# Second step of the fused DLRM tower in raw Bass: one-hot and feature-copy work shared between Scalar and Vector, a PE warm-up, and reordered loads and tile schedule

A Trainium2 kernel in raw Bass, reviewed for correctness before it was run.

## The reference

~~~python
import numpy as np
import jax
import jax.numpy as jnp
def _softmax(x, axis=-1):
    return jax.nn.softmax(x, axis=axis)
def _gelu(x):
    return jax.nn.gelu(x, approximate=True)
def _silu(x):
    return jax.nn.silu(x)
def _sigmoid(x):
    return jax.nn.sigmoid(x)
def _layernorm(x, axis=-1, eps=1e-05):
    m = jnp.mean(x, axis=axis, keepdims=True)
    v = jnp.var(x, axis=axis, keepdims=True)
    return (x - m) / jnp.sqrt(v + eps)
def _scatter_add(tgt, idx, src, axis=0):
    return tgt.at[idx].add(src)
def _segment_sum(src, seg, n):
    return jax.ops.segment_sum(src, seg, n)
kernel_name = 'mk_dlrm_tower_d1_rec_r8_40f16d'
def setup_inputs(seed: int=0):
    np.random.seed(seed)
    _w = jnp.asarray
    def _rec_inputs():
        import jax
        import jax.numpy as jnp
        _tk = jax.random.key(seed)
        ids = jnp.stack([jax.random.randint(jax.random.fold_in(_tk, 200 + f), (512,), 0, v, jnp.int32) for f, v in enumerate([1000, 12500, 1250, 1000, 125000, 1250, 12500, 1000, 1000, 1250, 1250, 12500, 1250, 1000, 12500, 1250, 1250, 1000, 12500, 1000, 1250, 1250, 12500, 1250, 12500, 12500])], axis=1)
        tbl_0 = 0.05 * jax.random.normal(jax.random.fold_in(_tk, 500 + 0), (1000, 128), jnp.float32)
        tbl_1 = 0.05 * jax.random.normal(jax.random.fold_in(_tk, 500 + 1), (12500, 128), jnp.float32)
        tbl_2 = 0.05 * jax.random.normal(jax.random.fold_in(_tk, 500 + 2), (1250, 128), jnp.float32)
        tbl_3 = 0.05 * jax.random.normal(jax.random.fold_in(_tk, 500 + 3), (1000, 128), jnp.float32)
        tbl_4 = 0.05 * jax.random.normal(jax.random.fold_in(_tk, 500 + 4), (125000, 128), jnp.float32)
        tbl_5 = 0.05 * jax.random.normal(jax.random.fold_in(_tk, 500 + 5), (1250, 128), jnp.float32)
        tbl_6 = 0.05 * jax.random.normal(jax.random.fold_in(_tk, 500 + 6), (12500, 128), jnp.float32)
        tbl_7 = 0.05 * jax.random.normal(jax.random.fold_in(_tk, 500 + 7), (1000, 128), jnp.float32)
        tbl_8 = 0.05 * jax.random.normal(jax.random.fold_in(_tk, 500 + 8), (1000, 128), jnp.float32)
        tbl_9 = 0.05 * jax.random.normal(jax.random.fold_in(_tk, 500 + 9), (1250, 128), jnp.float32)
        tbl_10 = 0.05 * jax.random.normal(jax.random.fold_in(_tk, 500 + 10), (1250, 128), jnp.float32)
        tbl_11 = 0.05 * jax.random.normal(jax.random.fold_in(_tk, 500 + 11), (12500, 128), jnp.float32)
        tbl_12 = 0.05 * jax.random.normal(jax.random.fold_in(_tk, 500 + 12), (1250, 128), jnp.float32)
        tbl_13 = 0.05 * jax.random.normal(jax.random.fold_in(_tk, 500 + 13), (1000, 128), jnp.float32)
        tbl_14 = 0.05 * jax.random.normal(jax.random.fold_in(_tk, 500 + 14), (12500, 128), jnp.float32)
        tbl_15 = 0.05 * jax.random.normal(jax.random.fold_in(_tk, 500 + 15), (1250, 128), jnp.float32)
        tbl_16 = 0.05 * jax.random.normal(jax.random.fold_in(_tk, 500 + 16), (1250, 128), jnp.float32)
        tbl_17 = 0.05 * jax.random.normal(jax.random.fold_in(_tk, 500 + 17), (1000, 128), jnp.float32)
        tbl_18 = 0.05 * jax.random.normal(jax.random.fold_in(_tk, 500 + 18), (12500, 128), jnp.float32)
        tbl_19 = 0.05 * jax.random.normal(jax.random.fold_in(_tk, 500 + 19), (1000, 128), jnp.float32)
        tbl_20 = 0.05 * jax.random.normal(jax.random.fold_in(_tk, 500 + 20), (1250, 128), jnp.float32)
        tbl_21 = 0.05 * jax.random.normal(jax.random.fold_in(_tk, 500 + 21), (1250, 128), jnp.float32)
        tbl_22 = 0.05 * jax.random.normal(jax.random.fold_in(_tk, 500 + 22), (12500, 128), jnp.float32)
        tbl_23 = 0.05 * jax.random.normal(jax.random.fold_in(_tk, 500 + 23), (1250, 128), jnp.float32)
        tbl_24 = 0.05 * jax.random.normal(jax.random.fold_in(_tk, 500 + 24), (12500, 128), jnp.float32)
        tbl_25 = 0.05 * jax.random.normal(jax.random.fold_in(_tk, 500 + 25), (12500, 128), jnp.float32)
        _rk = jax.random.fold_in(_tk, 7)
        r_dense_output = -0.000520686 + 1.00062 * jax.random.normal(jax.random.fold_in(_rk, 101), (512, 128), jnp.float32)
        W_top1 = 0.0405887 * jax.random.normal(jax.random.fold_in(_tk, 801), (607, 512), jnp.float32)
        W_top2 = 0.0441942 * jax.random.normal(jax.random.fold_in(_tk, 802), (512, 256), jnp.float32)
        W_top3 = 0.0625 * jax.random.normal(jax.random.fold_in(_tk, 803), (256, 1), jnp.float32)
        b_top1 = jnp.zeros((512,), jnp.float32)
        b_top2 = jnp.zeros((256,), jnp.float32)
        return (r_dense_output, ids, tbl_0, tbl_1, tbl_2, tbl_3, tbl_4, tbl_5, tbl_6, tbl_7, tbl_8, tbl_9, tbl_10, tbl_11, tbl_12, tbl_13, tbl_14, tbl_15, tbl_16, tbl_17, tbl_18, tbl_19, tbl_20, tbl_21, tbl_22, tbl_23, tbl_24, tbl_25, W_top1, b_top1, W_top2, b_top2, W_top3)
    r_dense_output, ids, tbl_0, tbl_1, tbl_2, tbl_3, tbl_4, tbl_5, tbl_6, tbl_7, tbl_8, tbl_9, tbl_10, tbl_11, tbl_12, tbl_13, tbl_14, tbl_15, tbl_16, tbl_17, tbl_18, tbl_19, tbl_20, tbl_21, tbl_22, tbl_23, tbl_24, tbl_25, W_top1, b_top1, W_top2, b_top2, W_top3 = _rec_inputs()
    def _L0_rec_setup():
        import jax, jax.numpy as jnp
        import numpy as np
        B, NUM_SPARSE, D = (2048, 26, 128)
        key = jax.random.key(seed)
        k1, k2 = jax.random.split(key)
        dense_output = jax.random.normal(k1, (B, D), dtype=jnp.float32)
        embeddings = jax.random.normal(k2, (B, NUM_SPARSE, D), dtype=jnp.float32)
        return {'dense_output': dense_output, 'embeddings': embeddings}
    _L0_rec_all = _L0_rec_setup()
    _L0_rec_in = {k: v for k, v in _L0_rec_all.items() if k in ()}
    del _L0_rec_all
    return {'r_dense_output': r_dense_output, 'ids': ids, 'tbl_0': tbl_0, 'tbl_1': tbl_1, 'tbl_2': tbl_2, 'tbl_3': tbl_3, 'tbl_4': tbl_4, 'tbl_5': tbl_5, 'tbl_6': tbl_6, 'tbl_7': tbl_7, 'tbl_8': tbl_8, 'tbl_9': tbl_9, 'tbl_10': tbl_10, 'tbl_11': tbl_11, 'tbl_12': tbl_12, 'tbl_13': tbl_13, 'tbl_14': tbl_14, 'tbl_15': tbl_15, 'tbl_16': tbl_16, 'tbl_17': tbl_17, 'tbl_18': tbl_18, 'tbl_19': tbl_19, 'tbl_20': tbl_20, 'tbl_21': tbl_21, 'tbl_22': tbl_22, 'tbl_23': tbl_23, 'tbl_24': tbl_24, 'tbl_25': tbl_25, 'W_top1': W_top1, 'b_top1': b_top1, 'W_top2': W_top2, 'b_top2': b_top2, 'W_top3': W_top3}
def reference(r_dense_output, ids, tbl_0, tbl_1, tbl_2, tbl_3, tbl_4, tbl_5, tbl_6, tbl_7, tbl_8, tbl_9, tbl_10, tbl_11, tbl_12, tbl_13, tbl_14, tbl_15, tbl_16, tbl_17, tbl_18, tbl_19, tbl_20, tbl_21, tbl_22, tbl_23, tbl_24, tbl_25, W_top1, b_top1, W_top2, b_top2, W_top3):
    import jax
    import jax.numpy as jnp
    def _L0_rec_ref(dense_output, embeddings):
        import jax, jax.numpy as jnp
        import numpy as np
        B, NUM_SPARSE, D = (2048, 26, 128)
        combined = jnp.concatenate([dense_output[:, None, :], embeddings], axis=1)
        interactions = jnp.einsum('bfd,bgd->bfg', combined, combined)
        F = combined.shape[1]
        iu, ju = jnp.triu_indices(F, k=1)
        interactions_flat = interactions[:, iu, ju]
        return jnp.concatenate([dense_output, interactions_flat], axis=1)
    e = jnp.stack([tbl_0[ids[:, 0]], tbl_1[ids[:, 1]], tbl_2[ids[:, 2]], tbl_3[ids[:, 3]], tbl_4[ids[:, 4]], tbl_5[ids[:, 5]], tbl_6[ids[:, 6]], tbl_7[ids[:, 7]], tbl_8[ids[:, 8]], tbl_9[ids[:, 9]], tbl_10[ids[:, 10]], tbl_11[ids[:, 11]], tbl_12[ids[:, 12]], tbl_13[ids[:, 13]], tbl_14[ids[:, 14]], tbl_15[ids[:, 15]], tbl_16[ids[:, 16]], tbl_17[ids[:, 17]], tbl_18[ids[:, 18]], tbl_19[ids[:, 19]], tbl_20[ids[:, 20]], tbl_21[ids[:, 21]], tbl_22[ids[:, 22]], tbl_23[ids[:, 23]], tbl_24[ids[:, 24]], tbl_25[ids[:, 25]]], axis=1)
    z = _L0_rec_ref(r_dense_output, e)
    z = z.reshape(z.shape[0], -1)
    h = jnp.concatenate([z, r_dense_output], axis=1)
    h = jnp.maximum(h @ W_top1 + b_top1, 0.0)
    h = jnp.maximum(h @ W_top2 + b_top2, 0.0)
    y = h @ W_top3
    return y
_drawn_inputs = setup_inputs
def setup_inputs(seed=0):
    import zlib
    import numpy as np
    out = dict(_drawn_inputs(seed))
    spreads = {'b_top1': (0.0, 0.1), 'b_top2': (0.0, 0.1)}
    factors = {}
    for name, (base, spread) in spreads.items():
        noise = np.random.default_rng([zlib.crc32(name.encode()), seed]).standard_normal(out[name].shape)
        drawn = base * np.exp(spread * noise) if base else spread * noise
        out[name] = jnp.asarray(drawn.astype(out[name].dtype))
    for name, factor in factors.items():
        out[name] = (out[name] * factor).astype(out[name].dtype)
    return out
~~~

## The kernel before

This version passed the check below.

~~~python
from contextlib import ExitStack
import concourse.bass as bass
from concourse import mybir
F32 = mybir.dt.float32
F32R = mybir.dt.float32r
I32 = mybir.dt.int32
ALU = mybir.AluOpType
ACT = mybir.ActivationFunctionType
P = 128
D = 128
BATCH = 512
TILES = BATCH // P
ROWS = [1000, 12500, 1250, 1000, 125000, 1250, 12500, 1000, 1000, 1250, 1250, 12500, 1250, 1000, 12500, 1250, 1250,
        1000, 12500, 1000, 1250, 1250, 12500, 1250, 12500, 12500]
TABLES = len(ROWS)
SLOTS = 32
USED = TABLES + 1
H1, H2 = 512, 256
ONEHOT = [0, 3, 7, 8, 13, 17, 19, 2]
GATHERED = [f for f in range(TABLES) if f not in ONEHOT]
NHOT = len(ONEHOT)
TP = 125
DEPTH = [ROWS[f] // TP for f in ONEHOT]
MAXDEPTH = max(DEPTH)
HOT_BEFORE = [sum(DEPTH[:j]) for j in range(NHOT + 1)]
SLOT_FEATURE = [0] + [1 + f for f in ONEHOT] + [1 + f for f in GATHERED]
QUAD = 4
ROW_UNITS = [range(q, min(q + QUAD, len(GATHERED))) for q in range(0, len(GATHERED), QUAD)]
NU = len(ROW_UNITS)
GROUPS = P // QUAD
CHUNK = 8
CHUNKS = GROUPS // CHUNK
PITCH = 128
GCOLS = USED - 1
PAIRS = USED * (USED - 1) // 2
KT = 3
KP = PAIRS // KT
RAW_RING, SPLIT_RING, IDS_RING, HOT_RING, X_RING = 3, 2, 3, 6, 2
def packed_blocks():
    half, b = 14, 7
    blocks = [((g0, 1, ng), (f0, 0, nf)) for g0, ng, f0, nf in
              [(half, USED - half, 0, half), (b, b, 0, b), (3 * b, USED - 3 * b, half, b)]]
    for r in range(1, b):
        m = sum(1 for i in range(4) if i * b + r < USED)
        blocks.append(((r, b, m), (0, b, r)))
    return blocks
def packed_pairs():
    return [(g0 + i * gs, f0 + i * fs + j)
            for (g0, gs, ng), (f0, fs, nf) in packed_blocks() for i in range(ng) for j in range(nf)]
def schedule():
    hot = [("hot", j, 0) for j in range(NHOT)]
    rows = [[("rows", t, u) for u in range(NU)] for t in range(TILES)]
    steps = hot[:6] + rows[0] + hot[6:] + [("gram", 0, 0)] + rows[1]
    for t in range(TILES):
        if t >= 1:
            steps += [("l2", t - 1, 0)]
        steps += [("pairs", t, 0)]
        if t >= 1:
            steps += [("l3", t - 1, 0)]
        if t + 1 < TILES:
            steps += [("gram", t + 1, 0)]
        steps += [("l1", t, 0)]
        if t + 2 < TILES:
            steps += rows[t + 2]
    steps += [("l2", TILES - 1, 0), ("l3", TILES - 1, 0)]
    return steps
STEPS = schedule()
X_UNITS = [s for s in STEPS if s[0] in ("hot", "rows")]
X_INDEX = {s: n for n, s in enumerate(X_UNITS)}
def x_units_of(t):
    return 1 + max(n for n, (kind, a, _) in enumerate(X_UNITS) if kind == "hot" or a == t)
def build(nc, gather_ids, hot_ids, consts, tables, dense_t, w_dense, w_dense2, w_pairs, b1, w2, b2, w3, out):
    with ExitStack() as ctx:
        def sb(name, shape, dt=F32):
            return ctx.enter_context(nc.sbuf_tensor(name, shape, dt))
        def psum(name, shape, dt=F32):
            return ctx.enter_context(nc.psum_tensor(name, shape, dt))
        def sem(name):
            return ctx.enter_context(nc.semaphore(name))
        idx = sb("idx", [P, TILES, len(GATHERED)], I32)
        cst = sb("cst", [P, P + 2 * MAXDEPTH])
        ident = cst[:, 0:P]
        row_number = {1000: cst[0:TP, P:P + MAXDEPTH], 1250: cst[0:TP, P + MAXDEPTH:P + 2 * MAXDEPTH]}
        rows = sb("rows", [P, TILES, len(GATHERED), D])
        raw = sb("raw", [TP, RAW_RING, MAXDEPTH, D])
        hi = sb("hi", [TP, SPLIT_RING, MAXDEPTH, D], F32R)
        lo = sb("lo", [TP, SPLIT_RING, MAXDEPTH, D], F32R)
        ids_b = sb("ids_b", [TP, IDS_RING, BATCH], I32)
        hot = sb("hot", [TP, HOT_RING, BATCH], F32R)
        dense = sb("dense", [P, BATCH])
        x_t = sb("x_t", [P, BATCH, SLOTS])
        prod = sb("prod", [P, 2, GCOLS, GROUPS])
        PW = 4 * 7 * (SLOTS + 1)
        prod_b = sb("prod_b", [P, PW])
        packed = sb("packed", [P, 2, PAIRS])
        z_t = sb("z_t", [P, KT, P])
        wd = sb("wd", [P, H1])
        wd2 = sb("wd2", [P, H1])
        wds = sb("wds", [P, H1])
        wp = sb("wp", [P, KT, H1])
        w2s = sb("w2s", [P, H1 // P, H2])
        w3s = sb("w3s", [P, H2 // P])
        b2s = sb("b2s", [P, H2 // P])
        h1 = sb("h1", [P, H1])
        h2 = sb("h2", [P, H2])
        y = sb("y", [1, BATCH])
        ps_x = [psum(f"ps_x{i}", [P, BATCH]) for i in range(X_RING)]
        ps_g = [psum(f"ps_g{i}", [P, CHUNK, PITCH]) for i in range(2)]
        ps_l23 = psum("ps_l23", [P, 512])
        ps_l1 = psum("ps_l1", [P, H1])
        idx_in = sem("idx_in")
        cst_in = sem("cst_in")
        raw_in = [sem(f"raw_in{i}") for i in range(RAW_RING)]
        ids_in = [sem(f"ids_in{i}") for i in range(IDS_RING)]
        dense_in = sem("dense_in")
        wd_in = sem("wd_in")
        wp_in = sem("wp_in")
        w2_in = sem("w2_in")
        rows_in = [[sem(f"rows_in{t}_{u}") for u in range(NU)] for t in range(TILES)]
        pad_set = sem("pad_set")
        dense_set = sem("dense_set")
        ones_set = sem("ones_set")
        wd_summed = sem("wd_summed")
        hi_ready = sem("hi_ready")
        lo_ready = sem("lo_ready")
        hot_ready = sem("hot_ready")
        hot_used = sem("hot_used")
        x_ready = sem("x_ready")
        x_copied = sem("x_copied")
        gram_ready = sem("gram_ready")
        gram_copied = sem("gram_copied")
        turned = sem("turned")
        pairs_packed = sem("pairs_packed")
        pairs_turned = sem("pairs_turned")
        z_ready = sem("z_ready")
        l1_ready = sem("l1_ready")
        h1_ready = sem("h1_ready")
        l2_ready = sem("l2_ready")
        h2_ready = sem("h2_ready")
        l3_ready = sem("l3_ready")
        y_ready = sem("y_ready")
        out_done = sem("out_done")
        NBLOCKS = len(packed_blocks())
        block = ctx.enter_context(nc.Block())
        @block.sync
        def _(sp):
            sp.dma_start(idx[:], gather_ids).then_inc(idx_in, 16)
            sp.dma_start(cst[:], consts).then_inc(cst_in, 16)
            for j in range(NHOT):
                if j >= IDS_RING:
                    sp.wait_ge(hot_ready, HOT_BEFORE[j - IDS_RING + 1])
                sp.dma_start(ids_b[:, j % IDS_RING, :],
                             hot_ids[j:j + 1, :].to_broadcast([TP, BATCH])).then_inc(ids_in[j % IDS_RING], 16)
                if j >= RAW_RING:
                    sp.wait_ge(lo_ready, j - RAW_RING + 1)
                sp.dma_start(raw[:, j % RAW_RING, 0:DEPTH[j], :],
                             tables[ONEHOT[j]].rearrange("(p k) d -> p k d", p=TP)).then_inc(raw_in[j % RAW_RING], 16)
                if j == 0:
                    sp.dma_start(dense[:], dense_t).then_inc(dense_in, 16)
                if j == RAW_RING:
                    sp.dma_start(wd[:], w_dense).then_inc(wd_in, 16)
                    sp.dma_start(wd2[:], w_dense2).then_inc(wd_in, 16)
                    sp.dma_start(wp[0:KP, :, :], w_pairs.rearrange("(k p) n -> p k n", p=KP)).then_inc(wp_in, 16)
                    sp.dma_start(wp[KP:KP + 1, KT - 1, :], b1).then_inc(wp_in, 16)
                    sp.dma_start(w2s[:], w2.rearrange("(k p) n -> p k n", p=P)).then_inc(w2_in, 16)
                    sp.dma_start(w3s[:], w3).then_inc(w2_in, 16)
                    sp.dma_start(b2s[:], b2).then_inc(w2_in, 16)
            sp.wait_ge(y_ready, TILES)
            sp.dma_start(out, y[:]).then_inc(out_done, 16)
            sp.wait_ge(out_done, 16)
        @block.gpsimd
        def _(pool):
            pool.wait_ge(idx_in, 16)
            for t in range(TILES):
                for u in range(NU):
                    for g in ROW_UNITS[u]:
                        pool.indirect_dma_start(rows[:, t, g, :], None, tables[GATHERED[g]],
                                                bass.IndirectOffsetOnAxis(idx[:, t, g:g + 1], 0)
                                                ).then_inc(rows_in[t][u], 16)
        @block.tensor
        def _(pe):
            def x_bank(unit):
                n = X_INDEX[unit]
                if n >= X_RING:
                    pe.wait_ge(x_copied, n - X_RING + 1)
                return ps_x[n % X_RING]
            def hot_rows(j):
                bank = x_bank(("hot", j, 0))
                pe.wait_ge(hi_ready, j + 1)
                pe.wait_ge(lo_ready, j + 1)
                for k in range(DEPTH[j]):
                    n = HOT_BEFORE[j] + k
                    pe.wait_ge(hot_ready, n + 1)
                    pe.matmul(bank[:], hi[:, j % SPLIT_RING, k, :], hot[:, n % HOT_RING, :],
                              start=(k == 0), stop=False)
                    last = pe.matmul(bank[:], lo[:, j % SPLIT_RING, k, :], hot[:, n % HOT_RING, :],
                                     start=False, stop=(k == DEPTH[j] - 1))
                    if k < DEPTH[j] - 1:
                        last.then_inc(hot_used, 1)
                    else:
                        last.then_inc(x_ready, 1)
            def gathered_rows(t, u):
                bank = x_bank(("rows", t, u))
                pe.wait_ge(cst_in, 16)
                pe.wait_ge(rows_in[t][u], 16 * len(ROW_UNITS[u]))
                for i, g in enumerate(ROW_UNITS[u]):
                    last = pe.transpose(bank[:, i * P:(i + 1) * P], rows[:, t, g, :], ident)
                last.then_inc(x_ready, 1)
            def gram(t):
                pe.wait_ge(x_copied, x_units_of(t))
                if t == 0:
                    pe.wait_ge(pad_set, 1)
                    pe.wait_ge(dense_set, 1)
                x = x_t[:, t * P:(t + 1) * P, :].rearrange("d (i q) s -> d i q s", q=QUAD)
                for c in range(CHUNKS):
                    n = t * CHUNKS + c
                    if n >= 2:
                        pe.wait_ge(gram_copied, QUAD * (n - 1))
                    for i in range(CHUNK):
                        last = pe.matmul(ps_g[n % 2][:, i, 0:QUAD * GCOLS],
                                         x[:, c * CHUNK + i, :, :].rearrange("d q s -> d (q s)"),
                                         x[:, c * CHUNK + i, :, 1:USED], start=True, stop=True)
                    last.then_inc(gram_ready, 1)
            def turn_pairs(t):
                pe.wait_ge(pairs_packed, NBLOCKS * (t + 1))
                if t >= 1:
                    pe.wait_ge(h1_ready, t)
                for k in range(KT):
                    last = pe.transpose(ps_l1[0:KP, k * P:(k + 1) * P], packed[:, t % 2, k * KP:(k + 1) * KP], ident)
                last.then_inc(pairs_turned, 1)
            def layer1(t):
                if t == 0:
                    pe.wait_ge(wd_summed, 1)
                    pe.wait_ge(wp_in, 32)
                    pe.wait_ge(ones_set, 1)
                pe.wait_ge(z_ready, t + 1)
                for n in range(H1 // P):
                    o = ps_l1[:, n * P:(n + 1) * P]
                    pe.matmul(o, wds[:, n * P:(n + 1) * P], dense[:, t * P:(t + 1) * P], start=True, stop=False)
                    for k in range(KT):
                        kp = KP + (k == KT - 1)
                        last = pe.matmul(o, wp[0:kp, k, n * P:(n + 1) * P], z_t[0:kp, k, :],
                                         start=False, stop=(k == KT - 1))
                last.then_inc(l1_ready, 1)
            def layer2(t):
                if t == 0:
                    pe.wait_ge(w2_in, 48)
                else:
                    pe.wait_ge(y_ready, t)
                pe.wait_ge(h1_ready, t + 1)
                for n in range(H2 // P):
                    for k in range(H1 // P):
                        last = pe.matmul(ps_l23[:, n * P:(n + 1) * P], w2s[:, k, n * P:(n + 1) * P],
                                         h1[:, k * P:(k + 1) * P], start=(k == 0), stop=(k == H1 // P - 1))
                last.then_inc(l2_ready, 1)
            def layer3(t):
                pe.wait_ge(h2_ready, (H2 // P) * (t + 1))
                for k in range(H2 // P):
                    last = pe.matmul(ps_l23[0:1, 384:384 + P], w3s[:, k:k + 1], h2[:, k * P:(k + 1) * P],
                                     start=(k == 0), stop=(k == H2 // P - 1))
                last.then_inc(l3_ready, 1)
            for kind, a, u in STEPS:
                if kind == "hot":
                    hot_rows(a)
                elif kind == "rows":
                    gathered_rows(a, u)
                else:
                    {"gram": gram, "pairs": turn_pairs, "l1": layer1, "l2": layer2, "l3": layer3}[kind](a)
        @block.scalar
        def _(act):
            def high_part(j):
                act.wait_ge(raw_in[j % RAW_RING], 16 * (j // RAW_RING + 1))
                if j >= SPLIT_RING:
                    act.wait_ge(x_ready, X_INDEX[("hot", j - SPLIT_RING, 0)] + 1)
                act.activation(hi[:, j % SPLIT_RING, 0:DEPTH[j], :], raw[:, j % RAW_RING, 0:DEPTH[j], :],
                               ACT.Copy).then_inc(hi_ready, 1)
            def copy_x(unit):
                n = X_INDEX[unit]
                kind, a, u = unit
                act.wait_ge(x_ready, n + 1)
                if kind == "hot":
                    act.activation(x_t[:, :, 1 + a], ps_x[n % X_RING][:], ACT.Copy).then_inc(x_copied, 1)
                else:
                    g = ROW_UNITS[u]
                    act.activation(x_t[:, a * P:(a + 1) * P, 1 + NHOT + g[0]:1 + NHOT + g[-1] + 1],
                                   ps_x[n % X_RING][:, 0:len(g) * P].rearrange("d (s b) -> d b s", b=P),
                                   ACT.Copy).then_inc(x_copied, 1)
            def copy_gram(t):
                if t >= 2:
                    act.wait_ge(turned, t - 1)
                for c in range(CHUNKS):
                    n = t * CHUNKS + c
                    act.wait_ge(gram_ready, n + 1)
                    for q in range(QUAD):
                        p = slice(q * SLOTS, (q + 1) * SLOTS)
                        act.activation(prod[p, t % 2, :, c * CHUNK:(c + 1) * CHUNK].rearrange("p g i -> p i g"),
                                       ps_g[n % 2][p, :, q * GCOLS:(q + 1) * GCOLS], ACT.Copy
                                       ).then_inc(gram_copied, 1)
            def relu1(t):
                act.wait_ge(l1_ready, t + 1)
                if t >= 1:
                    act.wait_ge(l2_ready, t)
                act.activation(h1[:], ps_l1[:], ACT.Relu).then_inc(h1_ready, 1)
            def relu2(t):
                act.wait_ge(l2_ready, t + 1)
                if t == 0:
                    act.wait_ge(w2_in, 48)
                if t >= 1:
                    act.wait_ge(l3_ready, t)
                for n in range(H2 // P):
                    act.activation(h2[:, n * P:(n + 1) * P], ps_l23[:, n * P:(n + 1) * P], ACT.Relu,
                                   bias=b2s[:, n:n + 1]).then_inc(h2_ready, 1)
            high_part(0)
            high_part(1)
            for step in STEPS:
                kind, a, u = step
                if kind in ("hot", "rows"):
                    copy_x(step)
                    if kind == "hot" and a + 2 < NHOT:
                        high_part(a + 2)
                elif kind == "gram":
                    copy_gram(a)
                elif kind == "l1":
                    relu1(a)
                elif kind == "l2":
                    relu2(a)
        @block.vector
        def _(dve):
            def low_part(j):
                dve.wait_ge(hi_ready, j + 1)
                dve.tensor_tensor(lo[:, j % SPLIT_RING, 0:DEPTH[j], :], raw[:, j % RAW_RING, 0:DEPTH[j], :],
                                  hi[:, j % SPLIT_RING, 0:DEPTH[j], :].bitcast(F32),
                                  ALU.subtract).then_inc(lo_ready, 1)
            def one_hot(j):
                dve.wait_ge(ids_in[j % IDS_RING], 16 * (j // IDS_RING + 1))
                for k in range(DEPTH[j]):
                    n = HOT_BEFORE[j] + k
                    m = n - HOT_RING
                    if m >= 0:
                        jm = max(i for i in range(NHOT) if HOT_BEFORE[i] <= m)
                        km = m - HOT_BEFORE[jm]
                        if km < DEPTH[jm] - 1:
                            dve.wait_ge(hot_used, m - jm + 1)
                        else:
                            dve.wait_ge(x_ready, X_INDEX[("hot", jm, 0)] + 1)
                    dve.tensor_scalar(hot[:, n % HOT_RING, :], ids_b[:, j % IDS_RING, :],
                                      row_number[ROWS[ONEHOT[j]]][:, k:k + 1], None,
                                      ALU.is_equal).then_inc(hot_ready, 1)
            def turn_gram(t):
                dve.wait_ge(gram_copied, QUAD * CHUNKS * (t + 1))
                if t >= 1:
                    dve.wait_ge(pairs_packed, NBLOCKS * t)
                dve.transpose(prod_b[:, 0:GCOLS * SLOTS], prod[:, t % 2, :, :].rearrange("p g i -> p (g i)")
                              ).then_inc(turned, 1)
                dve.wait_ge(turned, t + 1)
                if t >= 2:
                    dve.wait_ge(pairs_turned, t - 1)
                at = 0
                for (g0, gs, ng), (f0, fs, nf) in packed_blocks():
                    step = gs * SLOTS + fs
                    first = (g0 - 1) * SLOTS + f0
                    base = first // step * step if step > SLOTS else first - first % SLOTS
                    v = prod_b[:, base:base + ng * step].rearrange("p (m s) -> p m s", s=step)
                    o = packed[:, t % 2, at:at + ng * nf].rearrange("p (m s) -> p m s", s=nf)
                    dve.tensor_copy(o, v[:, :, first - base:first - base + nf]).then_inc(pairs_packed, 1)
                    at += ng * nf
            def copy_z(t):
                dve.wait_ge(pairs_turned, t + 1)
                if t >= 1:
                    dve.wait_ge(l1_ready, t)
                dve.tensor_copy(z_t[0:KP, :, :], ps_l1[0:KP, 0:KT * P].rearrange("p (k b) -> p k b", b=P)
                                ).then_inc(z_ready, 1)
            def copy_y(t):
                dve.wait_ge(l3_ready, t + 1)
                dve.tensor_copy(y[:, t * P:(t + 1) * P], ps_l23[0:1, 384:384 + P]).then_inc(y_ready, 1)
            dve.memset(z_t[96:P, KT - 1, :], 1.0).then_inc(ones_set, 1)
            dve.memset(x_t[:, :, USED:SLOTS], 0.0).then_inc(pad_set, 1)
            dve.wait_ge(cst_in, 16)
            dve.wait_ge(ones_set, 1)
            for j in range(NHOT):
                low_part(j)
                one_hot(j)
                if j == 0:
                    dve.wait_ge(dense_in, 16)
                    dve.tensor_copy(x_t[:, :, 0].rearrange("d (t i q) -> d t i q", t=TILES, q=QUAD),
                                    dense[:].rearrange("d (t q i) -> d t i q", t=TILES, q=QUAD)
                                    ).then_inc(dense_set, 1)
            dve.wait_ge(wd_in, 32)
            dve.tensor_tensor(wds[:], wd[:], wd2[:], ALU.add).then_inc(wd_summed, 1)
            for kind, a, _ in STEPS:
                if kind == "gram":
                    turn_gram(a)
                elif kind == "pairs":
                    copy_z(a)
                elif kind == "l3":
                    copy_y(a)
def kernel(**inputs):
    import numpy as np
    import concourse.bacc as bacc
    from concourse import mybir as mb
    from concourse.bass_utils import run_bass_kernel_spmd as run
    nc = bacc.Bacc("TRN2", target_bir_lowering=False, num_devices=1)
    ids = np.ascontiguousarray(inputs["ids"])
    w1 = np.ascontiguousarray(inputs["W_top1"])
    number = {}
    for f in range(USED):
        for g in range(f + 1, USED):
            number[f, g] = D + len(number)
    order = [number[tuple(sorted((SLOT_FEATURE[g], SLOT_FEATURE[f])))] for g, f in packed_pairs()]
    consts = np.zeros((P, P + 2 * MAXDEPTH), np.float32)
    consts[:, 0:P] = np.eye(P, dtype=np.float32)
    for i, depth in enumerate((8, 10)):
        for p in range(TP):
            for k in range(depth):
                consts[p, P + i * MAXDEPTH + k] = p * depth + k
    placed = ids.reshape(TILES, QUAD, GROUPS, TABLES).transpose(0, 2, 1, 3).reshape(BATCH, TABLES)
    data = {
        "gather_ids": placed[:, GATHERED].reshape(TILES, P, len(GATHERED)).transpose(1, 0, 2),
        "hot_ids": placed[:, ONEHOT].T,
        "consts": consts,
        "dense_t": np.asarray(inputs["r_dense_output"]).T,
        "w_dense": w1[0:D],
        "w_dense2": w1[D + PAIRS:],
        "w_pairs": w1[order],
        "b1": np.asarray(inputs["b_top1"]).reshape(1, H1),
        "w2": inputs["W_top2"],
        "b2": np.asarray(inputs["b_top2"]).reshape(H2 // P, P).T,
        "w3": np.asarray(inputs["W_top3"]).reshape(H2 // P, P).T,
    }
    for f in range(TABLES):
        data[f"tbl_{f}"] = inputs[f"tbl_{f}"]
    arrays, ap = {}, {}
    for name, a in data.items():
        a = np.ascontiguousarray(a)
        arrays[f"in_{name}"] = a
        ap[name] = nc.dram_tensor(f"in_{name}", a.shape, mb.dt.from_np(a.dtype), kind="ExternalInput").ap()
    o = nc.dram_tensor("out_0", (1, BATCH), mb.dt.float32, kind="ExternalOutput").ap()
    build(nc, ap["gather_ids"], ap["hot_ids"], ap["consts"], [ap[f"tbl_{f}"] for f in range(TABLES)], ap["dense_t"],
          ap["w_dense"], ap["w_dense2"], ap["w_pairs"], ap["b1"], ap["w2"], ap["b2"], ap["w3"], o)
    r = run(nc, [arrays], core_ids=[0])
    return r.results[0]["out_0"].reshape(BATCH, 1)
~~~

## The change

The change balances the engines of the fused lookup, interaction and MLP kernel. ScalarE builds the last one-hot column of every small table as Relu(1 - 2|id - row|), and from unit 15 on VectorE takes every second copy of a transposed feature bank into `x_t`. Ten zero bf16 matmuls warm the PE array while the first loads arrive. Hot and gathered units are interleaved, small constants and weights are loaded in the order of need, and `l2`/`l3` move behind `pairs` and `l1` so the PE waits less.

~~~diff
--- before.py
+++ after.py
@@ -2,8 +2,9 @@
 import concourse.bass as bass
 from concourse import mybir
 F32 = mybir.dt.float32
 F32R = mybir.dt.float32r
+BF16 = mybir.dt.bfloat16
 I32 = mybir.dt.int32
 ALU = mybir.AluOpType
 ACT = mybir.ActivationFunctionType
 P = 128
@@ -20,10 +21,12 @@
 GATHERED = [f for f in range(TABLES) if f not in ONEHOT]
 NHOT = len(ONEHOT)
 TP = 125
 DEPTH = [ROWS[f] // TP for f in ONEHOT]
-MAXDEPTH = max(DEPTH)
-HOT_BEFORE = [sum(DEPTH[:j]) for j in range(NHOT + 1)]
+DEPTHS = (8, 10)
+MAXDEPTH = max(DEPTHS)
+BY_SCALAR = 1
+HOT_BEFORE = [sum(d - BY_SCALAR for d in DEPTH[:j]) for j in range(NHOT + 1)]
 SLOT_FEATURE = [0] + [1 + f for f in ONEHOT] + [1 + f for f in GATHERED]
 QUAD = 4
 ROW_UNITS = [range(q, min(q + QUAD, len(GATHERED))) for q in range(0, len(GATHERED), QUAD)]
 NU = len(ROW_UNITS)
@@ -34,8 +37,9 @@
 GCOLS = USED - 1
 PAIRS = USED * (USED - 1) // 2
 KT = 3
 KP = PAIRS // KT
+WARM_UP = 10
 RAW_RING, SPLIT_RING, IDS_RING, HOT_RING, X_RING = 3, 2, 3, 6, 2
 def packed_blocks():
     half, b = 14, 7
     blocks = [((g0, 1, ng), (f0, 0, nf)) for g0, ng, f0, nf in
@@ -47,27 +51,33 @@
 def packed_pairs():
     return [(g0 + i * gs, f0 + i * fs + j)
             for (g0, gs, ng), (f0, fs, nf) in packed_blocks() for i in range(ng) for j in range(nf)]
 def schedule():
-    hot = [("hot", j, 0) for j in range(NHOT)]
     rows = [[("rows", t, u) for u in range(NU)] for t in range(TILES)]
-    steps = hot[:6] + rows[0] + hot[6:] + [("gram", 0, 0)] + rows[1]
+    early = rows[0] + rows[1][:NHOT - 1 - NU]
+    steps = [("hot", 0, 0)]
+    for j in range(1, NHOT):
+        steps += [("hot", j, 0), early[j - 1]]
+    steps += [("gram", 0, 0)] + rows[1][NHOT - 1 - NU:]
     for t in range(TILES):
+        steps += [("pairs", t, 0)]
         if t >= 1:
             steps += [("l2", t - 1, 0)]
-        steps += [("pairs", t, 0)]
-        if t >= 1:
-            steps += [("l3", t - 1, 0)]
         if t + 1 < TILES:
             steps += [("gram", t + 1, 0)]
         steps += [("l1", t, 0)]
+        if t >= 1:
+            steps += [("l3", t - 1, 0)]
         if t + 2 < TILES:
             steps += rows[t + 2]
     steps += [("l2", TILES - 1, 0), ("l3", TILES - 1, 0)]
     return steps
 STEPS = schedule()
 X_UNITS = [s for s in STEPS if s[0] in ("hot", "rows")]
 X_INDEX = {s: n for n, s in enumerate(X_UNITS)}
+BY_VECTOR = [n >= 2 * NHOT - 1 and n % 2 == 1 for n in range(len(X_UNITS))]
+def copies(n, by_vector):
+    return BY_VECTOR[:n].count(by_vector)
 def x_units_of(t):
     return 1 + max(n for n, (kind, a, _) in enumerate(X_UNITS) if kind == "hot" or a == t)
 def build(nc, gather_ids, hot_ids, consts, tables, dense_t, w_dense, w_dense2, w_pairs, b1, w2, b2, w3, out):
     with ExitStack() as ctx:
@@ -77,17 +87,22 @@
             return ctx.enter_context(nc.psum_tensor(name, shape, dt))
         def sem(name):
             return ctx.enter_context(nc.semaphore(name))
         idx = sb("idx", [P, TILES, len(GATHERED)], I32)
-        cst = sb("cst", [P, P + 2 * MAXDEPTH])
-        ident = cst[:, 0:P]
-        row_number = {1000: cst[0:TP, P:P + MAXDEPTH], 1250: cst[0:TP, P + MAXDEPTH:P + 2 * MAXDEPTH]}
+        ident_s = sb("ident", [P, P])
+        ident = ident_s[:]
+        numbers = sb("numbers", [TP, 4 * MAXDEPTH])
+        row_number, minus_row_number = [
+            {d: numbers[:, (i + s) * MAXDEPTH:(i + s + 1) * MAXDEPTH] for i, d in enumerate(DEPTHS)} for s in (0, 2)]
         rows = sb("rows", [P, TILES, len(GATHERED), D])
         raw = sb("raw", [TP, RAW_RING, MAXDEPTH, D])
         hi = sb("hi", [TP, SPLIT_RING, MAXDEPTH, D], F32R)
         lo = sb("lo", [TP, SPLIT_RING, MAXDEPTH, D], F32R)
         ids_b = sb("ids_b", [TP, IDS_RING, BATCH], I32)
         hot = sb("hot", [TP, HOT_RING, BATCH], F32R)
+        hot_s = sb("hot_s", [TP, 2, BY_SCALAR, BATCH], F32R)
+        distance = sb("distance", [TP, BATCH])
+        zeros = sb("zeros", [P, BATCH // 2])
         dense = sb("dense", [P, BATCH])
         x_t = sb("x_t", [P, BATCH, SLOTS])
         prod = sb("prod", [P, 2, GCOLS, GROUPS])
         PW = 4 * 7 * (SLOTS + 1)
@@ -108,9 +123,10 @@
         ps_g = [psum(f"ps_g{i}", [P, CHUNK, PITCH]) for i in range(2)]
         ps_l23 = psum("ps_l23", [P, 512])
         ps_l1 = psum("ps_l1", [P, H1])
         idx_in = sem("idx_in")
-        cst_in = sem("cst_in")
+        numbers_in = sem("numbers_in")
+        ident_in = sem("ident_in")
         raw_in = [sem(f"raw_in{i}") for i in range(RAW_RING)]
         ids_in = [sem(f"ids_in{i}") for i in range(IDS_RING)]
         dense_in = sem("dense_in")
         wd_in = sem("wd_in")
@@ -124,10 +140,13 @@
         hi_ready = sem("hi_ready")
         lo_ready = sem("lo_ready")
         hot_ready = sem("hot_ready")
         hot_used = sem("hot_used")
+        hot_s_ready = sem("hot_s_ready")
+        distance_ready = sem("distance_ready")
+        zeros_set = sem("zeros_set")
         x_ready = sem("x_ready")
-        x_copied = sem("x_copied")
+        x_copied = {False: sem("x_copied_by_scalar"), True: sem("x_copied_by_vector")}
         gram_ready = sem("gram_ready")
         gram_copied = sem("gram_copied")
         turned = sem("turned")
         pairs_packed = sem("pairs_packed")
@@ -139,26 +158,37 @@
         h2_ready = sem("h2_ready")
         l3_ready = sem("l3_ready")
         y_ready = sem("y_ready")
         out_done = sem("out_done")
+        def x_places(unit):
+            kind, a, u = unit
+            bank = ps_x[X_INDEX[unit] % X_RING]
+            if kind == "hot":
+                return x_t[:, :, 1 + a], bank[:]
+            g = ROW_UNITS[u]
+            return (x_t[:, a * P:(a + 1) * P, 1 + NHOT + g[0]:1 + NHOT + g[-1] + 1],
+                    bank[:, 0:len(g) * P].rearrange("d (s b) -> d b s", b=P))
         NBLOCKS = len(packed_blocks())
         block = ctx.enter_context(nc.Block())
         @block.sync
         def _(sp):
             sp.dma_start(idx[:], gather_ids).then_inc(idx_in, 16)
-            sp.dma_start(cst[:], consts).then_inc(cst_in, 16)
             for j in range(NHOT):
-                if j >= IDS_RING:
-                    sp.wait_ge(hot_ready, HOT_BEFORE[j - IDS_RING + 1])
-                sp.dma_start(ids_b[:, j % IDS_RING, :],
-                             hot_ids[j:j + 1, :].to_broadcast([TP, BATCH])).then_inc(ids_in[j % IDS_RING], 16)
                 if j >= RAW_RING:
                     sp.wait_ge(lo_ready, j - RAW_RING + 1)
                 sp.dma_start(raw[:, j % RAW_RING, 0:DEPTH[j], :],
                              tables[ONEHOT[j]].rearrange("(p k) d -> p k d", p=TP)).then_inc(raw_in[j % RAW_RING], 16)
+                if j >= IDS_RING:
+                    sp.wait_ge(hot_ready, HOT_BEFORE[j - IDS_RING + 1])
+                    sp.wait_ge(hot_s_ready, BY_SCALAR * (j - IDS_RING + 1))
+                sp.dma_start(ids_b[:, j % IDS_RING, :],
+                             hot_ids[j:j + 1, :].to_broadcast([TP, BATCH])).then_inc(ids_in[j % IDS_RING], 16)
                 if j == 0:
+                    sp.dma_start(numbers[:], consts[0:TP, P:]).then_inc(numbers_in, 16)
+                if j == 1:
+                    sp.dma_start(ident_s[:], consts[:, 0:P]).then_inc(ident_in, 16)
                     sp.dma_start(dense[:], dense_t).then_inc(dense_in, 16)
-                if j == RAW_RING:
+                if j == NHOT - 1:
                     sp.dma_start(wd[:], w_dense).then_inc(wd_in, 16)
                     sp.dma_start(wd2[:], w_dense2).then_inc(wd_in, 16)
                     sp.dma_start(wp[0:KP, :, :], w_pairs.rearrange("(k p) n -> p k n", p=KP)).then_inc(wp_in, 16)
                     sp.dma_start(wp[KP:KP + 1, KT - 1, :], b1).then_inc(wp_in, 16)
@@ -181,34 +211,40 @@
         def _(pe):
             def x_bank(unit):
                 n = X_INDEX[unit]
                 if n >= X_RING:
-                    pe.wait_ge(x_copied, n - X_RING + 1)
+                    m = n - X_RING
+                    pe.wait_ge(x_copied[BY_VECTOR[m]], copies(m + 1, BY_VECTOR[m]))
                 return ps_x[n % X_RING]
             def hot_rows(j):
                 bank = x_bank(("hot", j, 0))
                 pe.wait_ge(hi_ready, j + 1)
                 pe.wait_ge(lo_ready, j + 1)
                 for k in range(DEPTH[j]):
-                    n = HOT_BEFORE[j] + k
-                    pe.wait_ge(hot_ready, n + 1)
-                    pe.matmul(bank[:], hi[:, j % SPLIT_RING, k, :], hot[:, n % HOT_RING, :],
-                              start=(k == 0), stop=False)
-                    last = pe.matmul(bank[:], lo[:, j % SPLIT_RING, k, :], hot[:, n % HOT_RING, :],
+                    n, ks = HOT_BEFORE[j] + k, k - (DEPTH[j] - BY_SCALAR)
+                    if ks < 0:
+                        pe.wait_ge(hot_ready, n + 1)
+                        one_hot = hot[:, n % HOT_RING, :]
+                    else:
+                        pe.wait_ge(hot_s_ready, BY_SCALAR * j + ks + 1)
+                        one_hot = hot_s[:, j % 2, ks, :]
+                    pe.matmul(bank[:], hi[:, j % SPLIT_RING, k, :], one_hot, start=(k == 0), stop=False)
+                    last = pe.matmul(bank[:], lo[:, j % SPLIT_RING, k, :], one_hot,
                                      start=False, stop=(k == DEPTH[j] - 1))
-                    if k < DEPTH[j] - 1:
+                    if ks < 0:
                         last.then_inc(hot_used, 1)
-                    else:
-                        last.then_inc(x_ready, 1)
+                last.then_inc(x_ready, 1)
             def gathered_rows(t, u):
                 bank = x_bank(("rows", t, u))
-                pe.wait_ge(cst_in, 16)
+                pe.wait_ge(ident_in, 16)
                 pe.wait_ge(rows_in[t][u], 16 * len(ROW_UNITS[u]))
                 for i, g in enumerate(ROW_UNITS[u]):
                     last = pe.transpose(bank[:, i * P:(i + 1) * P], rows[:, t, g, :], ident)
                 last.then_inc(x_ready, 1)
             def gram(t):
-                pe.wait_ge(x_copied, x_units_of(t))
+                for by_vector in (False, True):
+                    if copies(x_units_of(t), by_vector):
+                        pe.wait_ge(x_copied[by_vector], copies(x_units_of(t), by_vector))
                 if t == 0:
                     pe.wait_ge(pad_set, 1)
                     pe.wait_ge(dense_set, 1)
                 x = x_t[:, t * P:(t + 1) * P, :].rearrange("d (i q) s -> d i q s", q=QUAD)
@@ -258,8 +294,11 @@
                 for k in range(H2 // P):
                     last = pe.matmul(ps_l23[0:1, 384:384 + P], w3s[:, k:k + 1], h2[:, k * P:(k + 1) * P],
                                      start=(k == 0), stop=(k == H2 // P - 1))
                 last.then_inc(l3_ready, 1)
+            pe.wait_ge(zeros_set, 1)
+            for _ in range(WARM_UP):
+                pe.matmul(ps_l1[:], zeros[:].bitcast(BF16)[:, 0:P], zeros[:].bitcast(BF16), start=True, stop=True)
             for kind, a, u in STEPS:
                 if kind == "hot":
                     hot_rows(a)
                 elif kind == "rows":
@@ -273,19 +312,29 @@
                 if j >= SPLIT_RING:
                     act.wait_ge(x_ready, X_INDEX[("hot", j - SPLIT_RING, 0)] + 1)
                 act.activation(hi[:, j % SPLIT_RING, 0:DEPTH[j], :], raw[:, j % RAW_RING, 0:DEPTH[j], :],
                                ACT.Copy).then_inc(hi_ready, 1)
+            def one_hot(j):
+                act.wait_ge(ids_in[j % IDS_RING], 16 * (j // IDS_RING + 1))
+                if j == 0:
+                    act.wait_ge(numbers_in, 16)
+                for ks in range(BY_SCALAR):
+                    k = DEPTH[j] - BY_SCALAR + ks
+                    n = BY_SCALAR * j + ks
+                    if n >= 1:
+                        act.wait_ge(hot_s_ready, n)
+                    act.activation(distance[:], ids_b[:, j % IDS_RING, :], ACT.Abs,
+                                   bias=minus_row_number[DEPTH[j]][:, k:k + 1]).then_inc(distance_ready, 1)
+                    act.wait_ge(distance_ready, n + 1)
+                    act.activation(hot_s[:, j % 2, ks, :], distance[:], ACT.Relu, bias=1.0,
+                                   scale=-2.0).then_inc(hot_s_ready, 1)
             def copy_x(unit):
                 n = X_INDEX[unit]
-                kind, a, u = unit
+                if BY_VECTOR[n]:
+                    return
                 act.wait_ge(x_ready, n + 1)
-                if kind == "hot":
-                    act.activation(x_t[:, :, 1 + a], ps_x[n % X_RING][:], ACT.Copy).then_inc(x_copied, 1)
-                else:
-                    g = ROW_UNITS[u]
-                    act.activation(x_t[:, a * P:(a + 1) * P, 1 + NHOT + g[0]:1 + NHOT + g[-1] + 1],
-                                   ps_x[n % X_RING][:, 0:len(g) * P].rearrange("d (s b) -> d b s", b=P),
-                                   ACT.Copy).then_inc(x_copied, 1)
+                to, bank = x_places(unit)
+                act.activation(to, bank, ACT.Copy).then_inc(x_copied[False], 1)
             def copy_gram(t):
                 if t >= 2:
                     act.wait_ge(turned, t - 1)
                 for c in range(CHUNKS):
@@ -310,15 +359,18 @@
                 for n in range(H2 // P):
                     act.activation(h2[:, n * P:(n + 1) * P], ps_l23[:, n * P:(n + 1) * P], ACT.Relu,
                                    bias=b2s[:, n:n + 1]).then_inc(h2_ready, 1)
             high_part(0)
+            one_hot(0)
             high_part(1)
+            one_hot(1)
             for step in STEPS:
                 kind, a, u = step
                 if kind in ("hot", "rows"):
                     copy_x(step)
                     if kind == "hot" and a + 2 < NHOT:
                         high_part(a + 2)
+                        one_hot(a + 2)
                 elif kind == "gram":
                     copy_gram(a)
                 elif kind == "l1":
                     relu1(a)
@@ -332,20 +384,14 @@
                                   hi[:, j % SPLIT_RING, 0:DEPTH[j], :].bitcast(F32),
                                   ALU.subtract).then_inc(lo_ready, 1)
             def one_hot(j):
                 dve.wait_ge(ids_in[j % IDS_RING], 16 * (j // IDS_RING + 1))
-                for k in range(DEPTH[j]):
+                for k in range(DEPTH[j] - BY_SCALAR):
                     n = HOT_BEFORE[j] + k
-                    m = n - HOT_RING
-                    if m >= 0:
-                        jm = max(i for i in range(NHOT) if HOT_BEFORE[i] <= m)
-                        km = m - HOT_BEFORE[jm]
-                        if km < DEPTH[jm] - 1:
-                            dve.wait_ge(hot_used, m - jm + 1)
-                        else:
-                            dve.wait_ge(x_ready, X_INDEX[("hot", jm, 0)] + 1)
+                    if n >= HOT_RING:
+                        dve.wait_ge(hot_used, n - HOT_RING + 1)
                     dve.tensor_scalar(hot[:, n % HOT_RING, :], ids_b[:, j % IDS_RING, :],
-                                      row_number[ROWS[ONEHOT[j]]][:, k:k + 1], None,
+                                      row_number[DEPTH[j]][:, k:k + 1], None,
                                       ALU.is_equal).then_inc(hot_ready, 1)
             def turn_gram(t):
                 dve.wait_ge(gram_copied, QUAD * CHUNKS * (t + 1))
                 if t >= 1:
@@ -372,11 +418,19 @@
                                 ).then_inc(z_ready, 1)
             def copy_y(t):
                 dve.wait_ge(l3_ready, t + 1)
                 dve.tensor_copy(y[:, t * P:(t + 1) * P], ps_l23[0:1, 384:384 + P]).then_inc(y_ready, 1)
+            def copy_x(unit):
+                n = X_INDEX[unit]
+                if not BY_VECTOR[n]:
+                    return
+                dve.wait_ge(x_ready, n + 1)
+                to, bank = x_places(unit)
+                dve.tensor_copy(to, bank).then_inc(x_copied[True], 1)
+            dve.memset(zeros[:], 0.0).then_inc(zeros_set, 1)
             dve.memset(z_t[96:P, KT - 1, :], 1.0).then_inc(ones_set, 1)
             dve.memset(x_t[:, :, USED:SLOTS], 0.0).then_inc(pad_set, 1)
-            dve.wait_ge(cst_in, 16)
+            dve.wait_ge(numbers_in, 16)
             dve.wait_ge(ones_set, 1)
             for j in range(NHOT):
                 low_part(j)
                 one_hot(j)
@@ -386,10 +440,13 @@
                                     dense[:].rearrange("d (t q i) -> d t i q", t=TILES, q=QUAD)
                                     ).then_inc(dense_set, 1)
             dve.wait_ge(wd_in, 32)
             dve.tensor_tensor(wds[:], wd[:], wd2[:], ALU.add).then_inc(wd_summed, 1)
-            for kind, a, _ in STEPS:
-                if kind == "gram":
+            for step in STEPS:
+                kind, a, _ = step
+                if kind in ("hot", "rows"):
+                    copy_x(step)
+                elif kind == "gram":
                     turn_gram(a)
                 elif kind == "pairs":
                     copy_z(a)
                 elif kind == "l3":
@@ -406,14 +463,15 @@
     for f in range(USED):
         for g in range(f + 1, USED):
             number[f, g] = D + len(number)
     order = [number[tuple(sorted((SLOT_FEATURE[g], SLOT_FEATURE[f])))] for g, f in packed_pairs()]
-    consts = np.zeros((P, P + 2 * MAXDEPTH), np.float32)
+    consts = np.zeros((P, P + 4 * MAXDEPTH), np.float32)
     consts[:, 0:P] = np.eye(P, dtype=np.float32)
-    for i, depth in enumerate((8, 10)):
+    for i, depth in enumerate(DEPTHS):
         for p in range(TP):
             for k in range(depth):
                 consts[p, P + i * MAXDEPTH + k] = p * depth + k
+                consts[p, P + (i + 2) * MAXDEPTH + k] = -(p * depth + k)
     placed = ids.reshape(TILES, QUAD, GROUPS, TABLES).transpose(0, 2, 1, 3).reshape(BATCH, TABLES)
     data = {
         "gather_ids": placed[:, GATHERED].reshape(TILES, P, len(GATHERED)).transpose(1, 0, 2),
         "hot_ids": placed[:, ONEHOT].T,
~~~

## The check

The check is the build for the chip, then a run in the instruction-level simulator with its race detector on. The run must end, and the outputs must be finite and agree with the reference within bounds. The ways it can end:

A. it passes
B. a data race: two accesses to the same memory (SBUF, PSUM or DRAM) that nothing orders, a PSUM bank conflict among them
C. a semaphore race: a wait that different increments can meet, or an increment or clear that is not ordered with a wait and can change what the wait sees
D. deadlock or hang: instructions wait on each other for ever, whether the build finds the cycle, the simulator stops, or the run times out
E. NaN or inf turns up in an output or on the way
F. wrong values: finite, but they differ from the reference by more than the check allows
G. a read of memory that was never written or still holds another tile's data, or an access out of bounds
H. the build refuses the kernel: no space, an operand or instruction that the hardware rules do not allow, or a check of the builder such as low-precision accumulation
I. the chip stops the program with an error

## The review, before the run

**Unit numbering.** `X_UNITS` now runs hot0=0, hot1=1, r0_0=2, hot2=3, up to r0_4=10, hot6=11, r1_0=12, hot7=13, r1_1=14. Then r1_2..4 are 15–17, tile 2 is 18–22 and tile 3 is 23–27. `BY_VECTOR` marks 15, 17, ..., 27, all gathered units in bank 1.

**`ps_x` banks.** Unit n waits only for unit n-2, the last user of its bank, on the semaphore of the engine that copied it. Unit 17 waits vector ≥ 1, unit 18 scalar ≥ 16 (0–14 and 16), unit 19 vector ≥ 2, unit 23 vector ≥ 4. Each `x_copied` semaphore has one incrementing engine.

**`x_t` into gram.** `x_units_of` gives 14, 18, 23 and 28. The waits are scalar 14/16/19/21 and vector none/2/4/7, which match the counts. ACT and DVE write interleaved slots of one tile, but at disjoint addresses. The earlier version already had the dense copy (DVE, slot 0) beside the hot0 copy (ACT, slot 1).

**`hot` ring.** `HOT_BEFORE` is 0, 7, ..., 49, 58. `hot_used` now rises once for each n, so `hot_used ≥ n - 5` frees the slot of n-6. The last k of every table is the scalar column and carries `x_ready` alone.

**`hot_s` and `distance`.** `hot_s[j % 2]` is rewritten after `high_part(j)` has waited for `x_ready` of hot j-2. `distance` is read after `distance_ready ≥ n+1` and overwritten after `hot_s_ready ≥ n`. PE waits `hot_s_ready ≥ j+1`.

**`ids_b` and `raw`.** ids_b has two readers, and SP waits for both: `hot_ready ≥ HOT_BEFORE[j-2]` and `hot_s_ready ≥ j-2`. The Relu that raises the latter follows the Abs that read ids_b. `raw` is still guarded by `lo_ready`, which follows `hi_ready`.

**Deadlock at the start.** DVE's n=6 needs hot_used 1, and PE supplies it from n=0 once hi 0, lo 0 and the warm-up are done. ACT `one_hot(j)` follows copy hot(j-2), while the ids of j need only table j-3 finished. The dense load sits at SP j=1, before any SP wait. The weights at j=7 depend on nothing after DVE's hot loop.

**Deadlock in the tile loop.** DVE does turn_gram 0, then copies 15 and 17. PE can produce 15 and 16 without DVE, and 17 after copy 15. ACT passes copy 16 before `copy_gram(1)`. At t=1, copy_z(1) precedes turn_gram(2), so layer1(1) gets z_ready 2. copy_y(0) precedes layer2(1)'s `y_ready ≥ 1`. The tail l3 2, l2 3, l3 3 has y_ready 3 and h2_ready 8 available in order.

**`ps_l1`, `ps_l23`, `h1`, `h2` under the new order.** turn_pairs(t) waits h1_ready t, and layer1 waits z_ready. layer2(t) follows layer3(t-1), which waited for h2, and itself waits y_ready t. relu1(t) waits l2_ready t and relu2(t) waits l3_ready t. No two engines share a bank unordered. The warm-up writes `ps_l1` in PE program order before its first use.

**Constants.** `numbers` is [125, 40] from `consts[0:TP, P:]`. Positive rows start at columns 0 and 10, negative rows at 20 and 30. Both readers wait `numbers_in`; PE waits `ident_in`.

**Numerics.** Ids below 1250 are exact in fp32. Relu(1 - 2d) is 1 at d=0 and 0 for integer d ≥ 1. Both values are exact in the F32R output, and 7 or 9 vector columns plus one scalar column cover every depth.

**Space.** The tiles add up to about 203,080 bytes per partition, up from about 195,800. That is above 192 KiB, but the Trainium skill's SBUF page gives about 208 KiB (212,992 bytes) usable on trn2. PSUM stays at 8 banks.

**Least trust.** The new operand forms deserve it: `zeros[:].bitcast(BF16)`, which must turn 256 fp32 columns into 512 bf16 columns; an int32 input to `ACT.Abs`; and the float `bias=1.0`. The shapes fit if the builder takes them, and the existing Relu call in `relu1` already uses a default bias.

A 87%, B 3%, C 1%, D 2%, E 0.5%, F 1.5%, G 1%, H 3.5%, I 0.5%

Forecast: A

## The result

The version passed the check.

## Why

The run shows only that the build finished, the run ended, the race detector stayed silent and the outputs were finite and agreed within the bounds. The reasons below come from the code, and the slips named are not run.

**Start-up order of VectorE.** Its whole one-hot loop stands before its `for step in STEPS` loop, so it can copy no bank until all eight tables are done. `n >= 2 * NHOT - 1` allows for that, since unit 15 is the first after `gram` 0. Without the threshold, odd unit 1 (hot 1) would be VectorE's.
- In code order, VectorE would stand at column n=20, the last of table 2, waiting for `hot_used` 15.
- PE would stand at the bank wait of unit 3 (hot 2), waiting for VectorE's copy of unit 1.
- PE would have given only 14 increments, from tables 0 and 1. Each would wait for the other for ever.

**Copies by two engines.** Each engine has its own `x_copied` semaphore. PE waits for `copies(m + 1, BY_VECTOR[m])` on the semaphore of the engine that emptied that bank. The gram waits are scalar 14, 16, 19, 21, and vector 2, 4, 7 from the second gram on. One shared counter could have reached its value through the other engine's later copy, with the bank still unread.

**`ids_b`.** It now has two readers, VectorE and ScalarE. SP waits for both before a reload, and the new line is `sp.wait_ge(hot_s_ready, BY_SCALAR * (j - IDS_RING + 1))`. The raise follows the Relu, which waits for the Abs that read the ids. `hot_ready` counts VectorE's columns only, and the `lo_ready` of a table says nothing of ScalarE's Abs for that same table. Without the new line the DMA could overwrite ids that ScalarE still reads.

**The `hot` ring.** `HOT_BEFORE` sums `d - BY_SCALAR`, and every VectorE column raises `hot_used` once, so `n - HOT_RING + 1` names the last user of the slot. Had `HOT_BEFORE` kept full depths, n would have run ahead of the count and the loop would have stalled.

**`hot_s` and `distance`.** Slot `j % 2` is rewritten only after `high_part(j)` has waited for `x_ready` of hot j-2, whose last matmul pair reads that slot. `distance` is fenced by `distance_ready` before the Relu and by `hot_s_ready` before the next Abs.

**Tile loop.** In each trip `copy_z` precedes the next `turn_gram` on VectorE, as `turn_pairs` precedes the next `gram` on PE. `layer2(t)` waits for `y_ready` t, and `layer3(t-1)` comes earlier on PE, so moving `l3` behind `l1` closes no cycle.

**Values.** The ids and row numbers of the one-hot tables lie below 1250 and are exact in fp32. Relu(1 - 2d) is 1 at d=0 and 0 at every integer d of 1 or more. The last column of each table is built this way and the others by `is_equal`, so each row is covered once.

**Not settled.** The pass shows that the build took `zeros[:].bitcast(BF16)`, the int32 input of `ACT.Abs` and the immediate `bias=1.0`, but not by which rule. Nothing here measures time, so any gain from the warm-up, the interleaving or the shared copies is unproven.

## On a chip

The pass leaves open whether ten bf16 matmuls on zeros hold the PE clock up until the real work starts, since the Trainium skill's TensorE page speaks of about 3.4 µs of activity and says that idle gaps drop the clock again. It also leaves open how the chip evaluates Abs and Relu; by the code, any distance of 0.5 or more still gives 0, so a small error in Abs could do harm only at distance zero. How exactly the chip handles the F32R operands rests on nothing shown.

## The review in hindsight

The forecast was right. The step that decided it was numbering all 28 units, giving the bank rule with four of its waits as numbers and every gram wait as a number for each of the two copy semaphores, then walking the start-up and the tile loop engine by engine. Naming both readers of `ids_b` and the wait that covers each closed the race that the second reader could have opened.

The place it trusted least, the operand forms, was the right remainder: those lines depend on what the builder accepts, which the code cannot prove, and the pass then showed them accepted. It did not say why the vector copies start at unit 15, although that threshold is what keeps VectorE's one-hot loop from waiting on its own later copies. Its numbering puts no vector copy before unit 15, so its start-up walk and its conclusion stand.

## What to carry to other kernels

When work of one engine is split between two, give each engine its own completion semaphore, derive every wait on it from a count of that engine's share alone, and wait on both semaphores where a reader needs both shares. List the readers of each shared input again, because a reload that waited for one reader must now be ordered after both, for example by a wait for each or by one wait on an increment that follows both, as `lo_ready` follows `hi_ready` for `raw`. Check the program order of the engine that takes on new work: a long loop placed before it can make the new work arrive too late for a ring that the loop itself needs.
